# A change to a kernel

A Trainium2 kernel in raw Bass. Each change is traced through the code before it is run; then its result is given, and at the end why.

## The inputs

From the reference program:

~~~python
kernel_name = 'mk_adj_ffn_d1_adj_r2_af7ca8'
~~~

The reference program's inputs, by name, type and shape:

~~~text
x: float32 [16, 512, 128]
adj: int32 [16, 512, 512]
L0_gnn_W: float32 [128, 128]
L0_gnn_a: float32 [1, 256]
L0_ffn_Wr: float32 [128, 8]
L0_ffn_br: float32 [8]
L0_ffn_W1: float32 [8, 128, 256]
L0_ffn_b1: float32 [8, 256]
L0_ffn_W2: float32 [8, 256, 128]
L0_ffn_b2: float32 [8, 128]
L0_ffn_gamma: float32 [128]
L0_ffn_beta: float32 [128]
~~~

## The kernel

This version passes the check below. Parts that the changes do not touch are left out, as marked.

~~~python
from contextlib import ExitStack
import concourse.bass as bass
from concourse import mybir
F32 = mybir.dt.float32
F32R = mybir.dt.float32r
BF16 = mybir.dt.bfloat16
I32 = mybir.dt.int32
U32 = mybir.dt.uint32
ALU = mybir.AluOpType
ACT = mybir.ActivationFunctionType
AX_X = mybir.AxisListType.X
P = 128
MASKED = float(2**53)
ALPHA = 0.2
LN_EPS = 1e-5
CAPACITY_FACTOR = 1.25
TOP_K = 2
def batch_at(half, n):
    h = half + n // 2
    return 2 * h + n % 2, h, n % 2
def gat_moe_kernel(nc, x, adj, gnn_w, gnn_a, w_router, b_router, w1, b1, w2, b2, gamma, beta, out):
    B, N, D = x.shape
    E, _, F = w1.shape
    T = N // P
# ... lines 25 to 28 left out
    assert D == P and N == BANK and T * T == 16 and B % 2 == 0 and B >= 8 and KC == 4
    capacity = float(-(-int(B * N * CAPACITY_FACTOR) // E))
    x_dram = x.rearrange("b (t p) d -> b p t d", t=T)
    out_dram = out.rearrange("b (t p) d -> b p t d", t=T)
    adj_dram = adj.rearrange("b (t p) j -> b p t j", t=T)
    with ExitStack() as ctx:
# ... lines 35 to 38 left out
        def sem(name):
            return ctx.enter_context(nc.semaphore(name))
        x_all = sb("x_all", [P, B, T * D])
        x1_all = sb("x1_all", [P, B, T * D])
        x2t_all = sb("x2t_all", [P, B, N])
# ... lines 44 to 56 left out
        mask = sb("mask", [P, T, N], BF16)
        xnt = sb("xnt", [P, N])
        whx = [sb(f"whx{i}", [P, T, WHX]) for i in range(2)]
        masked_dst = sb("masked_dst", [P, T, N])
        leaky = sb("leaky", [P, T, N])
        logit = sb("logit", [P, T, N])
        prob_t = sb("prob_t", [P, T, N])
# ... lines 64 to 74 left out
        rstd12 = [sb(f"rstd12_{i}", [P, 2, T]) for i in range(2)]
# ... lines 76 to 81 left out
        nb2 = [sb(f"nb2_{i}", [P, T]) for i in range(2)]
# ... lines 83 to 103 left out
        top_w = sb("top_w", [B, 4])
        onehot = sb("onehot", [B, TOP_K, E])
        w_diag = sb("w_diag", [B, B, TOP_K])
        onehot_t = sb("onehot_t", [E, B, TOP_K])
        w_dense_t = sb("w_dense_t", [E, B])
        top_exp = sb("top_exp", [B, 2])
        r_neg = sb("r_neg", [B, 1])
        gate_bc = sb("gate_bc", [P, B * TOP_K])
        b1_sel = sb("b1_sel", [P, FC, B * TOP_K])
        b2_rows = sb("b2_rows", [B, D])
        b2_spread = nc.dram_tensor("b2_spread", [B, D], F32, kind="Internal")
        w1_parts = sb("w1_parts", [P, E, 2, F], F32R)
        w2r = [sb(f"w2r{i}", [P, TOP_K, FC, D]) for i in range(2)]
        w2s = [sb(f"w2s{i}", [P, TOP_K, FC, D]) for i in range(2)]
# ... lines 118 to 124 stand in the diff
            h_exp = early("h_exp", [P, T * D])
            x1_part = early("x1_part", [P, T * D])
        b2_mix = sb("b2_mix", [P, B, D])
        x2t_hi = [sb(f"x2t_hi{i}", [P, N], F32R) for i in range(2)]
        x2t_lo = [sb(f"x2t_lo{i}", [P, N], F32R) for i in range(2)]
        w1_pair = [sb(f"w1_pair{i}", [P, TOP_K, 2, F], F32R) for i in range(2)]
        sb("after_attention", [P, 3 * T * D])
        hidden = [masked_dst, leaky]
        spare = [buf[:].rearrange("p t (u n) -> p (t u) n", u=N // P)[:, q * T:(q + 1) * T, :].rearrange("p t d -> p (t d)")
                 for buf in (logit, prob_t) for q in range(T)]
        zs, zn, out_sb, zg = spare[0:2], spare[2:4], spare[4:6], spare[6]
        banks = psum("banks", [P, 8, BANK])
        tr_ps = banks[:, 0, :]
        dst_ps = banks[:, 1, :]
# ... lines 139 to 149 left out
        s_adj = [sem("adj_loaded0"), sem("adj_loaded1")]
# ... lines 151 to 161 left out
        s_n2 = sem("norm2_bias")
# ... lines 163 to 166 left out
        s_wh = sem("whx_ready")
        s_dst = sem("dst_in_psum")
        s_mask = sem("mask_ready")
        s_md = sem("masked_dst_ready")
        s_shift = sem("row_shift_chain")
        s_leaky = sem("leaky_ready")
        s_logit = sem("logit_ready")
        s_lt = sem("logits_transposed")
        s_prob = sem("probs_ready")
        s_av = sem("attended")
        s_inv = sem("inverse_sums_ready")
        s_hatt = sem("h_att_ready")
        s_hexp = sem("h_exp_ready")
        s_x1 = sem("x1_ready")
# ... lines 181 to 188 stand in the diff
        s_rps = sem("router_psum")
        s_rdve = sem("router_vector")
        s_ract = sem("router_scalar")
        s_idx = sem("top_idx_ready")
        s_b2_row = sem("b2_rows_ready")
        s_b2_out = sem("b2_rows_spread")
        s_b2mix = [sem("b2_mix_loaded0"), sem("b2_mix_loaded1")]
        s_n2e = sem("norm2_end_chain")
        s_pick = [sem("first_w1_copied0"), sem("first_w1_copied1")]
        s_x1b = sem("x1b_ready")
        s_x2e = sem("x2_end_vector_tiles")
        s_x2ea = sem("x2_end_scalar_tiles")
        s_w1raw = sem("w1_raw_loaded")
# ... lines 202 to 226 left out
        def pipeline(engine, step, first, last, lead, lag):
            lo = first + lead + (first + lead) % 2
            hi = last - lag + 1
            hi -= hi % 2
            for i in range(first, lo):
                step(0, i)
            with engine.Fori(lo // 2, hi // 2) as half:
                step(half, 0)
                step(half, 1)
            for i in range(hi, last + 1):
                step(0, i)
        def in_range(half, n, last=B - 1):
            return not isinstance(half, int) or 0 <= 2 * half + n <= last
        s_met = {e.engine: sem(f"waits_met_{name}") for name, e in
                 (("sync", nc.sync), ("gpsimd", nc.gpsimd), ("vector", nc.vector), ("scalar", nc.scalar), ("tensor", nc.tensor))}
        router_steps = {}
# ... lines 243 to 249 stand in the diff
        B2_FIRST = 4
        def past(half, b, k):
            return not isinstance(half, int) or b >= k
        def waits_met(engine):
            engine.sem_inc(s_met[engine.engine], 1)
        def wait_x2(engine, half, b):
            if isinstance(half, int) and b >= END:
                engine.wait_ge(s_x2e, 2 if b == END else 2 + T)
                if b == END:
                    if engine.engine == nc.sync.engine:
# ... lines 260 to 269 stand in the diff
            def load_rows(half, n):
                b, h, par = batch_at(half, n)
                if past(half, b, 2):
                    sp.wait_ge(s_xt_ps, b - 1)
                    waits_met(sp)
                    sp.wait_ge(s_bn1, PAIRS * (b - 1))
                    waits_met(sp)
                sp.dma_start(x_rows[par][:], x_dram[b]).then_inc(s_xr[par], 16)
            def load_x(half, n):
                b, h, par = batch_at(half, n)
                if past(half, b, 2):
# ... lines 281 to 292 stand in the diff
                waits_met(sp)
                sp.wait_ge(s_x1, 2 * b + 2)
                waits_met(sp)
                sp.dma_start(x_all[:, b, :], x2s[par][:]).then_inc(s_x2k[par], 16)
            sp.dma_start(gnn_w_sb[:], gnn_w).then_inc(s_gw, 16)
            sp.dma_start(a_src[:], gnn_a[0:1, 0:D].rearrange("a d -> d a")).then_inc(s_gw, 16)
# ... lines 299 to 307 stand in the diff
            load_x(0, 1)
            def load_small():
                sp.dma_start(beta_less_one[:], beta.rearrange("(a d) -> a d", a=1).to_broadcast([P, D])).then_inc(s_gb, 16)
                sp.dma_start(gamma_bc[:], gamma.rearrange("(a d) -> a d", a=1).to_broadcast([P, D])).then_inc(s_gb, 16)
                sp.dma_start(wr_sb[:], w_router).then_inc(s_rw, 16)
                sp.dma_start(br_sb[:], b_router.rearrange("(a e) -> a e", a=1).to_broadcast([B, E])).then_inc(s_rw, 16)
# ... lines 314 to 321 stand in the diff
                    load_rows(half, n + 4)
                if in_range(half, n + 3) and past(half, n + 3, 2):
                    load_x(half, n + 3)
            step(0, -1)
            step(0, 0)
            step(0, 1)
            load_small()
            pipeline(sp, step, 2, LAST, LEAD + FIRST - 2, LAG)
            for b in range(B - 3, B):
                keep_x2(0, b)
            def load_w1(b):
                par = b % 2
                if b >= 2:
# ... lines 335 to 346 left out
            sp.wait_ge(s_x2t_ps, B)
            for par in range(2):
                sp.wait_ge(s_x2k[par], 16 * (B // 2))
# ... lines 350 to 365 left out
            for t in range(T):
                sp.wait_ge(s_o_last, t + 1)
                sp.dma_start(out_dram[B - 1, :, t, :], out_sb[1][:, t * D:(t + 1) * D]).then_inc(s_out_last, 16)
            sp.wait_ge(s_out_last, 16 * T)
            sp.wait_ge(s_store[0], 16 * (B // 2))
            sp.wait_ge(s_store[1], 16 * (B // 2 - 1))
        @block.gpsimd
        def _(pool):
            nc.gpsimd.memset(ident[:], 0.0).then_inc(s_ident, 1)
            pool.wait_ge(s_ident, 1)
            nc.gpsimd.affine_select(out=ident[:], in_=ident[:], compare_op=ALU.not_equal, fill=1.0, base=0,
                                    pattern=[[-1, P]], channel_multiplier=1).then_inc(s_const, 1)
            nc.gpsimd.memset(minus_half[:], -0.5).then_inc(s_const, 1)
# ... lines 379 to 384 stand in the diff
                first = in_range(half, n)
                second = in_range(half, n - NORM_LAG, END - 1)
                kinds = slice(0 if first else 1, 2 if second else 1)
                bn, rstd = bn12[par], rstd12[par]
                if past(half, b, 1):
                    pool.wait_ge(s_norm, base)
                if first:
                    if past(half, b, 2):
                        pool.wait_ge(s_wh, T * (b - 1))
                    pool.wait_ge(s_bn1, PAIRS * b + PAIRS)
                if second:
                    b2n = b - NORM_LAG
# ... lines 397 to 404 stand in the diff
                                        ALU.add).then_inc(s_norm, 1)
                if second:
                    nc.gpsimd.tensor_scalar(nm2[:], bn[:, 1, :, 1], -1.0, 0.0, ALU.mult, ALU.add).then_inc(s_n2, 1)
                pool.wait_ge(s_norm, base + 1)
                nc.gpsimd.tensor_tensor(rstd[:, kinds, :], var12[:, kinds, :],
                                        minus_half[:].unsqueeze(1).to_broadcast([P, 2, T])[:, kinds, :],
                                        ALU.pow).then_inc(s_norm, 1)
                if second:
                    pool.wait_ge(s_norm, base + 2)
                    pool.wait_ge(s_n2, 2 * b2n + 1)
                    nc.gpsimd.tensor_tensor(nb2[par][:], nm2[:], rstd[:, 1, :], ALU.mult).then_inc(s_n2, 1)
            def row_shifts(half, n):
                b, h, par = batch_at(half, n)
# ... lines 418 to 422 left out
                waits_met(pool)
                nc.gpsimd.tensor_scalar(src_alpha[:], src, ALPHA, 0.0, ALU.mult, ALU.add).then_inc(s_shift, 1)
                pool.wait_ge(s_md, T * b + T)
                nc.gpsimd.tensor_tensor(z_max[:], src, dst_max[:], ALU.add).then_inc(s_shift, 1)
                pool.wait_ge(s_shift, base + 2)
                waits_met(pool)
                nc.gpsimd.tensor_scalar(z_alpha[:], z_max[:], ALPHA, 0.0, ALU.mult, ALU.add).then_inc(s_shift, 1)
                nc.gpsimd.tensor_scalar(z_pos[:], z_max[:], 0.0, 1.0 - ALPHA, ALU.max, ALU.mult).then_inc(s_shift, 1)
                pool.wait_ge(s_shift, base + 4)
                nc.gpsimd.tensor_tensor(row_max[:], z_pos[:], z_alpha[:], ALU.add).then_inc(s_shift, 1)
# ... lines 433 to 435 left out
            def norm2_before_last():
                pool.wait_ge(s_n2, 2 * END)
                pool.wait_ge(s_mv2, T)
                nc.gpsimd.tensor_scalar(veps2[:], mv2[0][:, :, 1], LN_EPS, 1.0, ALU.add, ALU.mult).then_inc(s_n2e, 1)
                nc.gpsimd.tensor_scalar(nm2[:], mv2[0][:, :, 0], -1.0, 0.0, ALU.mult, ALU.add).then_inc(s_n2e, 1)
                pool.wait_ge(s_n2e, 2)
                nc.gpsimd.tensor_tensor(rstd2[0][:], veps2[:], minus_half[:], ALU.pow).then_inc(s_n2e, 1)
                pool.wait_ge(s_n2e, 3)
                nc.gpsimd.tensor_tensor(nb2_end[:], nm2[:], rstd2[0][:], ALU.mult).then_inc(s_n2e, 1)
            def norm2_last_tile(t):
                if t == 0:
                    pool.wait_ge(s_n2e, 4)
                pool.wait_ge(s_mv2, T + t + 1)
                nc.gpsimd.tensor_scalar(veps2[:, t:t + 1], mv2[1][:, t, 1:2], LN_EPS, 1.0, ALU.add, ALU.mult).then_inc(s_n2e, 1)
                pool.wait_ge(s_n2e, 5 + 2 * t)
                nc.gpsimd.tensor_tensor(rstd2[1][:, t:t + 1], veps2[:, t:t + 1], minus_half[:, t:t + 1],
                                        ALU.pow).then_inc(s_n2e, 1)
            def step(half, n):
                if in_range(half, n + 2, END - 1 + NORM_LAG):
# ... lines 455 to 465 stand in the diff
            pool.wait_ge(s_gb, 32)
            nc.gpsimd.tensor_scalar(beta_less_one[:], beta_less_one[:], -1.0, 1.0, ALU.add, ALU.mult).then_inc(s_const, 1)
            pool.wait_ge(s_const, 4)
            pool.wait_ge(s_idx, 1)
            e = pool.value_load(top_idx[0:1, 1:2], min_val=0, max_val=E - 1)
            pool.wait_ge(s_w1lo, 2)
            nc.gpsimd.tensor_copy(w1_pair[0][:, 1], w1_parts[:, e]).then_inc(s_pick[1], 1)
            pool.wait_ge(s_b2_row, 1)
            nc.gpsimd.dma_start(b2_spread[:, :], b2_rows[:]).then_inc(s_b2_out, 16)
            pool.wait_ge(s_b2_out, 16)
            for i, part in enumerate((slice(0, B2_FIRST), slice(B2_FIRST, B))):
                nc.gpsimd.dma_start(b2_mix[:, part, :], b2_spread[part, :].rearrange("(a b) d -> a b d", a=1).to_broadcast(
                    [P, part.stop - part.start, D])).then_inc(s_b2mix[i], 16)
            def norm3(half, n):
# ... lines 480 to 486 left out
                waits_met(pool)
                nc.gpsimd.tensor_scalar(veps3[:], mv3[par][:, :, 1], LN_EPS, 1.0, ALU.add, ALU.mult).then_inc(s_pch3, 1)
                nc.gpsimd.tensor_scalar(nm3[:], mv3[par][:, :, 0], -1.0, 0.0, ALU.mult, ALU.add).then_inc(s_pch3, 1)
# ... lines 490 to 492 left out
                nc.gpsimd.tensor_tensor(nb3[par][:], nm3[:], rstd3[par][:], ALU.mult).then_inc(s_pch3, 1)
# ... lines 494 to 496 left out
            pipeline(pool, step2, 0, B - 2, 4, 3)
# ... lines 498 to 500 left out
            for t in range(T):
                pool.wait_ge(s_mv3_last, t + 1)
                nc.gpsimd.tensor_scalar(veps3[:, t:t + 1], mv3[par][:, t, 1:2], LN_EPS, 1.0, ALU.add,
                                        ALU.mult).then_inc(s_pow_last, 1)
# ... lines 505 to 508 left out
        def _(dve):
# ... lines 510 to 518 left out
            def stats1(half, n):
# ... lines 520 to 523 left out
                waits_met(dve)
# ... lines 525 to 527 left out
            def make_mask(half, n):
                b, h, par = batch_at(half, n)
                dve.wait_ge(s_adj[par], 16 * h + 16)
                if past(half, b, 1):
                    dve.wait_ge(s_md, T * b)
                waits_met(dve)
                nc.vector.tensor_scalar(mask[:], adj_sb[par][:], 0.0, -MASKED, ALU.is_le, ALU.mult).then_inc(s_mask, 1)
            def masked_max(half, n, t):
                b, h, par = batch_at(half, n)
                if t == 0:
                    dve.wait_ge(s_mask, b + 1)
# ... lines 539 to 544 left out
                waits_met(dve)
                nc.vector.tensor_tensor_reduce(out=masked_dst[:, t, :], in0=mask[:, t, :], in1=dst_ps, scale=1.0,
                                               scalar=-3e38, op0=ALU.add, op1=ALU.max,
                                               accum_out=dst_max[:, t:t + 1]).then_inc(s_md, 1)
            def logits(half, n, t):
# ... lines 550 to 555 left out
                nc.vector.scalar_tensor_tensor(out=logit[:, t, :], in0=masked_dst[:, t, :],
                                               scalar=shift_pos[:, t:t + 1], in1=leaky[:, t, :],
                                               op0=ALU.add, op1=ALU.max).then_inc(s_logit, 1)
# ... lines 559 to 564 left out
            def residual_pos(half, n):
                b, h, par = batch_at(half, n)
                dve.wait_ge(s_x[par], 16 * h + 16)
                if past(half, b, 1):
                    dve.wait_ge(s_x1, 2 * b)
                dve.wait_ge(s_hatt, T * b + T)
                waits_met(dve)
                nc.vector.scalar_tensor_tensor(out=x1_part[:], in0=h_att[:].rearrange("p t d -> p (t d)"), scalar=0.0,
                                               in1=x_all[:, b, :], op0=ALU.max, op1=ALU.add).then_inc(s_x1, 1)
            def residual_neg(half, n):
                b, h, par = batch_at(half, n)
                dve.wait_ge(s_hexp, b + 1)
                dve.wait_ge(s_x1, 2 * b + 1)
                waits_met(dve)
                nc.vector.scalar_tensor_tensor(out=x1_all[:, b, :], in0=h_exp[:], scalar=1.0, in1=x1_part[:],
                                               op0=ALU.min, op1=ALU.add).then_inc(s_x1, 1)
            def aggregate2(half, b, par):
                dve.wait_ge(s_bn2e, T)
                for t in range(T):
                    nc.vector.bn_aggr(mv2[par][:, t, :], bn2[:, t, :]).then_inc(s_mv2, 1)
            def stats2(half, n):
                b, h, par = batch_at(half, n)
                dve.wait_ge(s_x1, 2 * b + 2)
                if past(half, b, 2):
                    dve.wait_ge(s_n2, 2 * (b - 1))
                waits_met(dve)
                for t in range(0, T, 2):
                    nc.vector.bn_stats(bn12[1 - par][:, 1, t:t + 2, :].rearrange("p t k -> p (t k)"),
                                       x1_all[:, b, t * D:(t + 2) * D].rearrange("p (t d) -> p d t", t=2)).then_inc(s_bn2, 1)
            def stats2_before_last():
# ... lines 595 to 612 stand in the diff
                dve.wait_ge(s_n2e, 3)
                for t in range(1, T, 2):
                    tile = slice(t * D, (t + 1) * D)
                    nc.vector.tensor_scalar(x2s[0][:, tile], x1_all[:, END, tile], mv2[0][:, t, 0:1], rstd2[0][:, t:t + 1],
                                            ALU.subtract, ALU.mult).then_inc(s_x2e, 1)
            def scale_x2_last(t):
                tile = slice(t * D, (t + 1) * D)
                if t == 0:
                    dve.wait_ge(s_x2t_ps, END)
                    dve.wait_ge(s_x2k[1], 16 * (END // 2))
                dve.wait_ge(s_n2e, 6 + 2 * t)
                nc.vector.tensor_scalar(x2s[1][:, tile], x1_all[:, B - 1, tile], mv2[1][:, t, 0:1], rstd2[1][:, t:t + 1],
                                        ALU.subtract, ALU.mult).then_inc(s_x2e, 1)
            def split_w1_lo(part):
                es = slice(part * E // 2, (part + 1) * E // 2)
                dve.wait_ge(s_w1hi, part + 1)
                nc.vector.tensor_tensor(w1_parts[:, es, 1, :], w1_parts[:, es, 1, :].bitcast(F32),
                                        w1_parts[:, es, 0, :].bitcast(F32), ALU.subtract).then_inc(s_w1lo, 1)
            def step(half, n):
                if in_range(half, n):
                    masked_max(half, n, 2)
                if in_range(half, n - 2, B - 2):
                    residual_pos(half, n - 2)
                if in_range(half, n):
                    masked_max(half, n, 3)
                if in_range(half, n - 2, B - 2):
                    residual_neg(half, n - 2)
                if in_range(half, n - 2, END - 1):
                    stats2(half, n - 2)
                if in_range(half, n + 3):
# ... lines 643 to 650 stand in the diff
                    invert_sums(half, n - 1)
                if in_range(half, n):
                    logits(half, n, 1)
                if in_range(half, n):
                    logits(half, n, 2)
                if in_range(half, n + 1):
                    masked_max(half, n + 1, 0)
                if in_range(half, n + 1):
                    masked_max(half, n + 1, 1)
                if in_range(half, n):
                    logits(half, n, 3)
            stats1(0, 0)
            stats1(0, 1)
            make_mask(0, 0)
# ... lines 665 to 667 left out
            step(0, 0)
            split_w1_lo(0)
            step(0, 1)
            split_w1_lo(1)
            pipeline(dve, step, 2, B - 2, LEAD + FIRST - 2, (B - 1) - (LAST + 1 - LAG))
# ... lines 673 to 685 left out
            def residual_pos_tile(t):
                b, tile = B - 1, slice(t * D, (t + 1) * D)
# ... lines 688 to 690 left out
                nc.vector.scalar_tensor_tensor(out=x1_part[:, tile], in0=h_att[:, t, :], scalar=0.0,
                                               in1=x_all[:, b, tile], op0=ALU.max, op1=ALU.add).then_inc(s_x1, 1)
            def residual_neg_tile(t):
                b, tile = B - 1, slice(t * D, (t + 1) * D)
                dve.wait_ge(s_hexp, b + t + 1)
                dve.wait_ge(s_x1, 2 * b + 2 * t + 1)
                nc.vector.scalar_tensor_tensor(out=x1_all[:, b, tile], in0=h_exp[:, tile], scalar=1.0,
                                               in1=x1_part[:, tile], op0=ALU.min, op1=ALU.add).then_inc(s_x1, 1)
            def stats_tile(t):
                b, tile = B - 1, slice(t * D, (t + 1) * D)
                dve.wait_ge(s_x1, 2 * b + 2 * t + 2)
                if t == 0:
                    dve.wait_ge(s_mv2, T)
                nc.vector.bn_stats(bn2[:, t, :], x1_all[:, b, tile]).then_inc(s_bn2e, 1)
            def aggregate_tile(t):
                dve.wait_ge(s_bn2e, T + t + 1)
                nc.vector.bn_aggr(mv2[1][:, t, :], bn2[:, t, :]).then_inc(s_mv2, 1)
# ... lines 708 to 714 stand in the diff
            invert_sums(0, B - 2)
            logits(0, B - 1, 1)
            logits(0, B - 1, 2)
            residual_pos(0, B - 2)
            logits(0, B - 1, 3)
            residual_neg(0, B - 2)
            stats2_before_last()
# ... lines 722 to 728 stand in the diff
            aggregate_tile(0)
            invert_tile(2)
            residual_pos_tile(1)
            residual_neg_tile(1)
            stats_tile(1)
            aggregate_tile(1)
            invert_tile(3)
            residual_pos_tile(2)
            residual_neg_tile(2)
            scale_x2_before_last()
            stats_tile(2)
            aggregate_tile(2)
            residual_pos_tile(3)
# ... lines 742 to 751 left out
            def row_softmax(src, dst, s, n_act):
                link(nc.vector.reduce_max(s[:, 0:1], src, AX_X))
                link(nc.vector.tensor_scalar(s[:, 1:2], s[:, 0:1], -1.0, None, ALU.mult))
                dve.wait_ge(s_ract, n_act)
                link(nc.vector.reciprocal(s[:, 3:4], s[:, 2:3]))
                link(nc.vector.tensor_scalar(dst, r_exp[:], s[:, 3:4], None, ALU.mult))
# ... lines 758 to 762 left out
            link(nc.vector.scalar_tensor_tensor(out=r_logit[:], in0=r_ps[0:B, 0:E], scalar=1.0 / N, in1=br_sb[:],
                                                op0=ALU.mult, op1=ALU.add))
            link(nc.vector.reduce_max(r_s1[:, 0:1], r_logit[:], AX_X))
            link(nc.vector.tensor_scalar(r_s1[:, 1:2], r_s1[:, 0:1], -1.0, None, ALU.mult))
# ... lines 767 to 770 left out
            link(nc.vector.tensor_scalar(r_weight[:], r_exp[:], r_s1[:, 3:4], None, ALU.mult))
# ... lines 772 to 774 left out
            link(nc.vector.tensor_scalar(r_scale[:], r_scale[:], capacity / N, 1.0, ALU.mult, ALU.min))
            link(nc.vector.tensor_tensor(r_scaled[:], r_weight[:], r_scale[:], ALU.mult))
            link(nc.vector.max(top_val[:], r_scaled[:]))
            nc.vector.max_index(top_idx[:], top_val[:], r_scaled[:]).then_inc(s_idx, 1)
            link(nc.vector.tensor_scalar(r_neg[:], top_val[:, 0:1], -1.0, None, ALU.mult))
# ... lines 780 to 788 left out
            link(nc.vector.tensor_scalar(top_w[:, 0:1], top_exp[:, 1:2], 1.0, r_s2[:, 3:4], ALU.subtract, ALU.mult))
# ... lines 790 to 794 left out
            link(nc.vector.tensor_scalar(top_w[:, 0:1], top_w[:, 1:2], 1.0, None, ALU.add))
            link(nc.vector.reciprocal(top_w[:, 2:3], top_w[:, 0:1]))
            link(nc.vector.tensor_tensor(top_w[:, 3:4], top_w[:, 2:3], top_w[:, 1:2], ALU.mult))
            for k in range(TOP_K):
                link(nc.vector.tensor_scalar(w_diag[:, :, k], ident[0:B, 0:B], top_w[:, 2 + k:3 + k], None, ALU.mult))
# ... lines 800 to 806 left out
            link(nc.vector.tensor_tensor(onehot_t[:], onehot_t[:],
                                         gate_bc[0:E].rearrange("e (b k) -> e b k", k=TOP_K), ALU.mult))
            link(nc.vector.tensor_tensor(w_dense_t[:], onehot_t[:, :, 0], onehot_t[:, :, 1], ALU.add))
# ... lines 810 to 812 left out
            def add_b2(half, n):
# ... lines 814 to 816 left out
                nc.vector.tensor_tensor(x_all[:, b, :].rearrange("p (t d) -> p t d", t=T),
                                        x_all[:, b, :].rearrange("p (t d) -> p t d", t=T),
                                        b2_mix[:, b, :].unsqueeze(1).to_broadcast([P, T, D]), ALU.add).then_inc(s_x2b, 1)
            def add_beta(half, n):
                b, h, par = batch_at(half, n)
                nc.vector.tensor_tensor(x1_all[:, b, :].rearrange("p (t d) -> p t d", t=T),
                                        x1_all[:, b, :].rearrange("p (t d) -> p t d", t=T),
                                        beta_less_one[:].unsqueeze(1).to_broadcast([P, T, D]), ALU.add).then_inc(s_x1b, 1)
            def sum_z(half, n):
# ... lines 826 to 830 left out
                waits_met(dve)
                nc.vector.tensor_tensor(zs[par], y_ps[par], x_all[:, b, :], ALU.add).then_inc(s_z, 1)
            def stats3(half, n):
# ... lines 834 to 837 left out
                waits_met(dve)
                for t in range(T):
                    nc.vector.bn_stats(bn3[:, t, :], zs[par][:, t * D:(t + 1) * D]).then_inc(s_bn3, 1)
            def aggregate3(half, n):
# ... lines 842 to 845 left out
                waits_met(dve)
                for t in range(T):
                    nc.vector.bn_aggr(mv3[par][:, t, :], bn3[:, t, :]).then_inc(s_mv3, 1)
            def scale_gamma(half, n):
# ... lines 850 to 853 left out
                waits_met(dve)
                nc.vector.tensor_tensor(zg.rearrange("p (t d) -> p t d", t=T), zn[par].rearrange("p (t d) -> p t d", t=T),
                                        gamma_bc[:].unsqueeze(1).to_broadcast([P, T, D]), ALU.mult).then_inc(s_zg, 1)
            def finish(half, n):
# ... lines 858 to 862 left out
                waits_met(dve)
                nc.vector.tensor_tensor(out_sb[par], zg, x1_all[:, b, :], ALU.add).then_inc(s_o, 1)
            dve.wait_ge(s_gb, 32)
            for par in range(2):
                dve.wait_ge(s_x2k[par], 16 * (B // 2))
# ... lines 868 to 891 left out
            pipeline(dve, step2, 0, B - 3, 4, 2)
            def gamma_tile(t):
                par, tile = 1, slice(t * D, (t + 1) * D)
                nc.vector.scalar_tensor_tensor(out=zn[par][:, tile], in0=last_y_ps[t], scalar=mv3[par][:, t, 0:1],
                                               in1=gamma_bc[:], op0=ALU.subtract, op1=ALU.mult).then_inc(s_zg_last, 1)
            def out_tile(t):
                b, par, tile = B - 1, 1, slice(t * D, (t + 1) * D)
# ... lines 899 to 903 left out
                nc.vector.scalar_tensor_tensor(out=out_sb[par][:, tile], in0=zn[par][:, tile],
                                               scalar=rstd3[par][:, t:t + 1], in1=x1_all[:, b, tile], op0=ALU.mult,
                                               op1=ALU.add).then_inc(s_o_last, 1)
# ... lines 907 to 939 left out
        def _(act):
# ... lines 941 to 946 left out
            def copy_wh(half, n):
# ... lines 948 to 955 left out
                waits_met(act)
                for t in range(T):
                    nc.scalar.activation(whx[par][:, t, 0:D + 2], wh_ps[:, t, 0:D + 2], ACT.Copy,
                                         scale=rstd12[par][:, 0, t:t + 1]).then_inc(s_wh, 1)
            def leaky_part(half, n, t):
# ... lines 961 to 965 left out
                nc.scalar.activation(leaky[:, t, :], masked_dst[:, t, :], ACT.Identity,
                                     bias=shift_neg[:, t:t + 1], scale=ALPHA).then_inc(s_leaky, 1)
            def normalize(half, n):
                b, h, par = batch_at(half, n)
                act.wait_ge(s_inv, b + 1)
                if past(half, b, 1):
                    act.wait_ge(s_hexp, b)
                    act.wait_ge(s_x1, 2 * b - 1)
                for t in range(T):
                    nc.scalar.activation(h_att[:, t, :], av_ps[:, t, 0:D], ACT.Copy,
                                         scale=inv_sum[:, t:t + 1]).then_inc(s_hatt, 1)
            def exp_h(half, n):
                b, h, par = batch_at(half, n)
                act.wait_ge(s_hatt, T * b + T)
                if past(half, b, 1):
                    act.wait_ge(s_x1, 2 * b)
                nc.scalar.activation(h_exp[:], h_att[:].rearrange("p t d -> p (t d)"), ACT.Exp).then_inc(s_hexp, 1)
            def last_normalize(t):
                b = B - 1
                if t == 0:
                    act.wait_ge(s_hexp, b)
                    act.wait_ge(s_x1, 2 * b)
                act.wait_ge(s_inv, b + t + 1)
                nc.scalar.activation(h_att[:, t, :], last_av_ps[t][:, 0:D], ACT.Copy,
                                     scale=inv_sum[:, t:t + 1]).then_inc(s_hatt, 1)
                act.wait_ge(s_hatt, T * b + t + 1)
                nc.scalar.activation(h_exp[:, t * D:(t + 1) * D], h_att[:, t, :], ACT.Exp).then_inc(s_hexp, 1)
            def probs(half, n, t):
                b, h, par = batch_at(half, n)
                act.wait_ge(s_lt, T * b + t + 1)
# ... lines 996 to 1012 stand in the diff
                from_ps = dst_ps if isinstance(half, int) and b == END else tr_ps
                nc.scalar.activation(x2t_all[:, b, :], from_ps, ACT.Copy,
                                     accum_out=x2_sum[:, bass.ds(b, 1)]).then_inc(s_x2t, 1)
            def split_w1_hi(part):
                es = slice(part * E // 2, (part + 1) * E // 2)
                act.wait_ge(s_w1raw, 16)
                nc.scalar.copy(w1_parts[:, es, 0, :], w1_parts[:, es, 1, :].bitcast(F32)).then_inc(s_w1hi, 1)
# ... lines 1020 to 1027 stand in the diff
                    leaky_part(half, n, 1)
                if in_range(half, n + 1):
                    copy_wh(half, n + 1)
                if in_range(half, n):
                    leaky_part(half, n, 2)
                if in_range(half, n):
                    probs(half, n, 0)
                if in_range(half, n - 3, END - 2):
                    copy_x2t(half, n - 3)
                if in_range(half, n):
                    leaky_part(half, n, 3)
                if in_range(half, n - 1, B - 2):
                    normalize(half, n - 1)
                if in_range(half, n):
                    probs(half, n, 1)
                if in_range(half, n):
                    probs(half, n, 2)
                if in_range(half, n - 1, B - 2):
                    exp_h(half, n - 1)
                if in_range(half, n):
                    probs(half, n, 3)
# ... lines 1049 to 1061 left out
            leaky_part(0, 0, 2)
            probs(0, 0, 0)
            leaky_part(0, 0, 3)
            split_w1_hi(0)
            probs(0, 0, 1)
            probs(0, 0, 2)
            split_w1_hi(1)
            probs(0, 0, 3)
            pipeline(act, step, 1, B - 2, LEAD + FIRST - 1, (B - 1) - (LAST + 1 - LAG))
            def scale_x2_before_last():
                act.wait_ge(s_x2t_ps, END - 1)
                act.wait_ge(s_x2k[0], 16 * (END // 2))
                act.wait_ge(s_n2e, 4)
                for t in range(0, T, 2):
# ... lines 1076 to 1082 stand in the diff
            normalize(0, B - 2)
            probs(0, B - 1, 0)
            leaky_part(0, B - 1, 3)
# ... lines 1086 to 1092 stand in the diff
            copy_x2t(0, B - 4)
            last_normalize(2)
            copy_x2t(0, B - 3)
            last_normalize(3)
            scale_x2_before_last()
            copy_x2t(0, B - 2)
            act.wait_ge(s_mask, B)
            split_hi(0, 0)
            split_hi(0, 1)
            act.wait_ge(s_rdve, router_steps["shifted"])
            nc.scalar.activation(r_exp[:], r_logit[:], ACT.Exp, bias=r_s1[:, 1:2],
                                 accum_out=r_s1[:, 2:3]).then_inc(s_ract, 1)
            act.wait_ge(s_x2t_ps, B)
            nc.scalar.copy(x2t_all[:, B - 1, :], tr_ps).then_inc(s_x2t, 1)
# ... lines 1107 to 1111 left out
            nc.scalar.activation(r_exp[:], r_scaled[:], ACT.Exp, bias=r_neg[:],
                                 accum_out=r_s2[:, 2:3]).then_inc(s_ract, 1)
            nc.scalar.activation(top_exp[:], top_val[:, 0:TOP_K], ACT.Exp, bias=r_neg[:]).then_inc(s_ract, 1)
# ... lines 1115 to 1118 left out
            def norm_z(half, n):
# ... lines 1120 to 1123 left out
                waits_met(act)
                for t in range(T):
                    tile = slice(t * D, (t + 1) * D)
                    nc.scalar.activation(zn[par][:, tile], zs[par][:, tile], ACT.Identity, bias=nb3[par][:, t:t + 1],
                                         scale=rstd3[par][:, t:t + 1]).then_inc(s_zn, 1)
            def apply_gelu(half, n):
# ... lines 1130 to 1132 left out
                for kc in range(KC):
                    k, c = kc // FC, kc % FC
                    act.wait_ge(s_hid_ps, KC * b + kc + 1)
                    nc.scalar.activation(hidden[par][:, kc, :], hid_ps[kc], ACT.Gelu,
                                         bias=b1_sel[:, c, bass.ds(b * TOP_K + k, 1)]).then_inc(s_hid, 1)
            def scale_w2(half, n):
# ... lines 1139 to 1142 left out
                for k in range(TOP_K):
                    nc.scalar.activation(w2s[par][:, k], w2r[par][:, k], ACT.Copy,
                                         scale=gate_bc[:, bass.ds(b * TOP_K + k, 1)]).then_inc(s_w2, 1)
# ... lines 1146 to 1159 left out
            pipeline(act, step2, 0, B - 3, 4, 2)
# ... lines 1161 to 1165 left out
        def _(pe):
            def warm_up(times):
                for _ in range(times):
                    nc.tensor.matmul(lt_ps[0], ones[:], whx[0][:].rearrange("p t n -> p (t n)")[:, 0:N],
# ... lines 1170 to 1198 left out
            def transpose_x2(half, n):
# ... lines 1200 to 1213 left out
                for t in range(T):
                    last = nc.tensor.transpose(into[:, t * P:(t + 1) * P], x2s[par][:, t * D:(t + 1) * D], ident[:])
                last.then_inc(s_x2t_ps, 1)
# ... lines 1217 to 1239 left out
            def step(half, n):
                if in_range(half, n - 3, END - 2):
                    transpose_x2(half, n - 3)
                if in_range(half, n):
                    transpose_logits(half, n, 0)
                if in_range(half, n + 1):
                    spread_dst(half, n + 1)
                if in_range(half, n):
                    transpose_logits(half, n, 1)
                if in_range(half, n):
                    transpose_logits(half, n, 2)
                if in_range(half, n + 2):
                    transpose_x(half, n + 2)
                if in_range(half, n):
                    attend(half, n, 0)
                if in_range(half, n):
                    transpose_logits(half, n, 3)
                if in_range(half, n):
                    attend(half, n, 1)
                if in_range(half, n):
                    attend(half, n, 2)
                if in_range(half, n + 2):
                    project(half, n + 2)
                if in_range(half, n):
                    attend(half, n, 3)
# ... lines 1265 to 1289 left out
            pipeline(pe, step, 1, B - 2, LEAD + FIRST - 1, (B - 1) - (LAST + 1 - LAG))
# ... lines 1291 to 1308 left out
            for t in range(T):
                pe.wait_ge(s_x2e, 2 + t + 1)
                last = nc.tensor.matmul(r_ps[:, 64:65], x2s[(B - 1) % 2][:, t * D:(t + 1) * D], ones[:, 0:1],
# ... lines 1312 to 1340 left out
            def hidden_part(half, n, between=(None,) * KC):
# ... lines 1342 to 1346 left out
                for kc in range(KC):
# ... lines 1348 to 1352 left out
                    columns = slice(c * P, (c + 1) * P)
# ... lines 1354 to 1396 left out
            pipeline(pe, step2, 0, B - 3, 4, 0)
# ... lines 1398 to 1420 left out
~~~

## The check

Each version is built for the chip and then run in the instruction-level simulator with its race detector on. The run must end, and the outputs must be finite and agree with the reference within bounds. A version can fail by a data race, a semaphore race, a deadlock, NaN or inf, wrong values, a read of memory that it has not written, or a refusal by the build. The simulator fills memory that was never written with NaN and refuses most reads of bytes that still belong to an earlier tile.

## Change 1, to the kernel above

~~~diff
--- before.py
+++ after.py
@@ -118,7 +118,8 @@
         with ExitStack() as attention:
             def early(name, shape, dt=F32):
                 return attention.enter_context(nc.sbuf_tensor(name, shape, dt))
-            adj_sb = [early(f"adj_sb{i}", [P, T, N], I32) for i in range(2)]
+            adj_sb = [early(f"adj_sb{i}", [P, T, N], BF16) for i in range(2)]
+            early("spare", [P, 2, T, N], BF16)
             x_rows = [early(f"x_rows{i}", [P, T, D]) for i in range(2)]
             x2s = [early(f"x2s{i}", [P, T * D]) for i in range(2)]
             h_att = early("h_att", [P, T, D])
@@ -181,8 +182,7 @@
         s_bn2 = sem("bn2_stats")
         s_bn2e = sem("bn2_end_stats")
         s_mv2 = sem("mean_var2")
-        s_x2v = sem("x2_vector_tiles")
-        s_x2a = sem("x2_scalar_tiles")
+        s_x2 = sem("x2_ready")
         s_x2t_ps = sem("x2_transposed")
         s_x2t = sem("x2t_ready")
         s_x2k = [sem("x2_kept0"), sem("x2_kept1")]
@@ -243,7 +243,6 @@
         FIRST, LAST = -4, 16
         LEAD, LAG = 10, 5
         END = B - 2
-        V = 1
         NORM_LAG = 5
         PAIRS = T // 2
         WARM = (0, 4, 4, 8)
@@ -260,10 +259,7 @@
                         waits_met(engine)
                     engine.wait_ge(s_x2ea, 2)
             else:
-                engine.wait_ge(s_x2v, V * b + V)
-                if engine.engine == nc.sync.engine:
-                    waits_met(engine)
-                engine.wait_ge(s_x2a, (T - V) * (b + 1))
+                engine.wait_ge(s_x2, T * b + T)
         block = ctx.enter_context(nc.Block())
         @block.sync
         def _(sp):
@@ -281,12 +277,6 @@
                     sp.wait_ge(s_x[par], 16 * h)
                     waits_met(sp)
                 sp.dma_start(x_all[:, b, :].rearrange("p (t d) -> p t d", t=T), x_dram[b]).then_inc(s_x[par], 16)
-            def load_adj(half, n):
-                b, h, par = batch_at(half, n)
-                if past(half, b, 2):
-                    sp.wait_ge(s_mask, b - 1)
-                    waits_met(sp)
-                sp.dma_start(adj_sb[par][:], adj_dram[b]).then_inc(s_adj[par], 16)
             def keep_x2(half, n):
                 b, h, par = batch_at(half, n)
                 wait_x2(sp, half, b)
@@ -299,9 +289,7 @@
             sp.dma_start(a_dst[:], gnn_a[0:1, D:2 * D].rearrange("a d -> d a")).then_inc(s_gw, 16)
             load_rows(0, 0)
             load_rows(0, 1)
-            load_adj(0, 0)
             load_rows(0, 2)
-            load_adj(0, 1)
             load_rows(0, 3)
             sp.dma_start(w1_parts[:, :, 1, :].bitcast(F32), w1.rearrange("e p f -> p e f")).then_inc(s_w1raw, 16)
             load_x(0, 0)
@@ -314,8 +302,6 @@
                 sp.dma_start(b1_sb[:], b1).then_inc(s_rw, 16)
                 sp.dma_start(b2_sb[:], b2).then_inc(s_rw, 16)
             def step(half, n):
-                if in_range(half, n + 3) and past(half, n + 3, 2):
-                    load_adj(half, n + 3)
                 if in_range(half, n - 3, END - 2):
                     keep_x2(half, n - 3)
                 if in_range(half, n + 4) and past(half, n + 4, 4):
@@ -379,6 +365,25 @@
             nc.gpsimd.iota(expert_iota[:], pattern=[[1, E]], base=0, channel_multiplier=0,
                            allow_small_or_imprecise_dtypes=True).then_inc(s_const, 1)
             pool.wait_ge(s_const, 3)
+            def load_adj(half, n):
+                b, h, par = batch_at(half, n)
+                if past(half, b, 2):
+                    pool.wait_ge(s_mask, b - 1)
+                    waits_met(pool)
+                nc.gpsimd.dma_start(adj_sb[par][:], adj_dram[b]).then_inc(s_adj[par], 16)
+            def scale_x2(half, n):
+                b, h, par = batch_at(half, n)
+                if past(half, b, 2):
+                    pool.wait_ge(s_x2t_ps, b - 1)
+                    waits_met(pool)
+                    pool.wait_ge(s_x2k[par], 16 * h)
+                pool.wait_ge(s_x1, 2 * b + 2)
+                pool.wait_ge(s_n2, 2 * b + 2)
+                waits_met(pool)
+                for t in range(T):
+                    tile = slice(t * D, (t + 1) * D)
+                    nc.gpsimd.tensor_scalar(x2s[par][:, tile], x1_all[:, b, tile], rstd12[1 - par][:, 1, t:t + 1],
+                                            nb2[1 - par][:, t:t + 1], ALU.mult, ALU.add).then_inc(s_x2, 1)
             def norms(half, n):
                 b, h, par = batch_at(half, n)
                 base = 2 * b
@@ -397,8 +402,7 @@
                     if past(half, b2n, 1):
                         pool.wait_ge(s_n2, 2 * b2n)
                     if past(half, b2n, 2):
-                        pool.wait_ge(s_x2v, V * (b2n - 1))
-                        pool.wait_ge(s_x2a, (T - V) * (b2n - 1))
+                        pool.wait_ge(s_x2, T * (b2n - 1))
                     pool.wait_ge(s_bn2, PAIRS * b2n + PAIRS)
                 waits_met(pool)
                 nc.gpsimd.tensor_scalar(var12[:, kinds, :], bn[:, kinds, :, 2], 1.0 / D, LN_EPS, ALU.mult,
@@ -455,11 +459,20 @@
                     norms(half, n + 2)
                 if in_range(half, n):
                     row_shifts(half, n)
+                if in_range(half, n - 3, END - 1):
+                    scale_x2(half, n - 3)
+                if in_range(half, n + 3):
+                    load_adj(half, n + 3)
+            load_adj(0, 0)
+            load_adj(0, 1)
             norms(0, 0)
             norms(0, 1)
+            load_adj(0, 2)
             row_shifts(0, 0)
             norms(0, 2)
-            pipeline(pool, step, 1, LAST, LEAD + FIRST - 1, LAG)
+            load_adj(0, 3)
+            for n in range(1, LAST + 1):
+                step(0, n)
             norm2_before_last()
             for t in range(T):
                 norm2_last_tile(t)
@@ -595,18 +608,6 @@
                 dve.wait_ge(s_x1, 2 * END + 2)
                 for t in range(T):
                     nc.vector.bn_stats(bn2[:, t, :], x1_all[:, END, t * D:(t + 1) * D]).then_inc(s_bn2e, 1)
-            def scale_x2(half, n):
-                b, h, par = batch_at(half, n)
-                if past(half, b, 2):
-                    dve.wait_ge(s_x2t_ps, b - 1)
-                    dve.wait_ge(s_x2k[par], 16 * h)
-                dve.wait_ge(s_n2, 2 * b + 2)
-                waits_met(dve)
-                for t in range(V):
-                    tile = slice(t * D, (t + 1) * D)
-                    nc.vector.tensor_scalar(x2s[par][:, tile], x1_all[:, b, t * D:(t + 1) * D],
-                                            rstd12[1 - par][:, 1, t:t + 1], nb2[1 - par][:, t:t + 1], ALU.mult,
-                                            ALU.add).then_inc(s_x2v, 1)
             def scale_x2_before_last():
                 dve.wait_ge(s_x2t_ps, END - 1)
                 dve.wait_ge(s_x2k[0], 16 * (END // 2))
@@ -643,8 +644,6 @@
                     stats1(half, n + 3)
                 if in_range(half, n + 1):
                     make_mask(half, n + 1)
-                if in_range(half, n - 3, END - 1):
-                    scale_x2(half, n - 3)
                 if in_range(half, n):
                     logits(half, n, 0)
                 if in_range(half, n - 1, B - 2):
@@ -708,7 +707,6 @@
             masked_max(0, B - 1, 2)
             masked_max(0, B - 1, 3)
             residual_pos(0, B - 3)
-            scale_x2(0, B - 4)
             residual_neg(0, B - 3)
             stats2(0, B - 3)
             logits(0, B - 1, 0)
@@ -722,7 +720,6 @@
             aggregate2(0, END, 0)
             invert_tile(0)
             invert_tile(1)
-            scale_x2(0, B - 3)
             residual_pos_tile(0)
             residual_neg_tile(0)
             stats_tile(0)
@@ -996,17 +993,6 @@
                 if past(half, b, 1):
                     act.wait_ge(s_av, T * (b - 1) + t + 1)
                 nc.scalar.activation(prob_t[:, t, :], lt_ps[t % 2], ACT.Exp).then_inc(s_prob, 1)
-            def scale_x2(half, n):
-                b, h, par = batch_at(half, n)
-                if past(half, b, 2):
-                    act.wait_ge(s_x2t_ps, b - 1)
-                    act.wait_ge(s_x2k[par], 16 * h)
-                act.wait_ge(s_x1, 2 * b + 2)
-                act.wait_ge(s_n2, 2 * b + 2)
-                waits_met(act)
-                for t in range(V, T):
-                    nc.scalar.activation(x2s[par][:, t * D:(t + 1) * D], x1_all[:, b, t * D:(t + 1) * D], ACT.Identity,
-                                         bias=nb2[1 - par][:, t:t + 1], scale=rstd12[1 - par][:, 1, t:t + 1]).then_inc(s_x2a, 1)
             def copy_x2t(half, n):
                 b, h, par = batch_at(half, n)
                 act.wait_ge(s_x2t_ps, b + 1)
@@ -1020,8 +1006,6 @@
             def step(half, n):
                 if in_range(half, n + 1):
                     copy_xnt(half, n + 1)
-                if in_range(half, n - 3, END - 1):
-                    scale_x2(half, n - 3)
                 if in_range(half, n):
                     leaky_part(half, n, 0)
                 if in_range(half, n):
@@ -1076,7 +1060,6 @@
                     tile = slice(t * D, (t + 1) * D)
                     nc.scalar.activation(x2s[0][:, tile], x1_all[:, END, tile], ACT.Identity, bias=nb2_end[:, t:t + 1],
                                          scale=rstd2[0][:, t:t + 1]).then_inc(s_x2ea, 1)
-            scale_x2(0, B - 4)
             leaky_part(0, B - 1, 0)
             leaky_part(0, B - 1, 1)
             leaky_part(0, B - 1, 2)
@@ -1086,7 +1069,6 @@
             exp_h(0, B - 2)
             probs(0, B - 1, 1)
             probs(0, B - 1, 2)
-            scale_x2(0, B - 3)
             last_normalize(0)
             probs(0, B - 1, 3)
             last_normalize(1)
~~~

### Trace

1. Hunks in order.
   - `adj_sb` goes from I32 to BF16, with a filler `early("spare", [P, 2, T, N], BF16)`.
   - `s_x2v` and `s_x2a` merge into `s_x2`; `V` goes.
   - `wait_x2` waits on `T * b + T` of `s_x2`.
   - `load_adj` leaves sync for gpsimd.
   - `scale_x2` leaves vector and scalar for gpsimd, all T tiles.
   - `norms` waits on `s_x2`.
   - The pool `step` gains `scale_x2(n - 3)` and `load_adj(n + 3)`; its prologue gains four adj loads; `pipeline` becomes a Python loop.
   - The vector and scalar steps and tails lose their `scale_x2` calls.

2. Constants. N = BANK = 512, P = D = 128, T = 4. `LAST = 16` ends with `norms(18)`, whose second half is `b2n = 13`. The tail's `pool.wait_ge(s_n2, 2 * END)` fits B = 16, END = 14: batches 0..13 give 28.

3. Does the early region keep its layout? Before: two buffers of 4*512*4 = 8192 B, 16384 in all. After: two of 4096 plus 8192 of filler, again 16384. `x_rows`, `x2s` and the rest stay at their offsets. The total is unchanged, so space cannot newly run out.

4. Late tensors overlay the early region. `b2_mix` is 16*128*4 = 8192 B and now covers both adj buffers instead of the first only. `x2t_hi` and `x2t_lo` (4 * 2048) now cover the filler. Is the last adj reader done before `b2_mix` is written? The pool writes it after `s_idx`, `s_b2_row` and the spread DMA. `s_idx` is raised by the vector engine's router chain, which follows mask 15 and its `s_md` consumers. Mask 15 itself waited for adj DMA 15. Both adj buffers are dead by then.

5. Is a DMA from int32 `adj_dram` to BF16 legal? The old DMA from sync wrote an I32 tile, so the source is I32. The Trainium skill's DMA page ties a cast to the GpSimd queue, and the new DMA is issued there. `make_mask` tests `is_le 0.0`; casting an integer to bf16 keeps its sign and zero, so the mask values hold. A bf16 input with a bf16 output is an ordinary vector operand pair.

6. Adj buffer reuse. `load_adj(b)` waits for `s_mask >= b - 1`, i.e. masks 0..b-2, and mask b-2 is the last reader of that parity. For b = 2 the value is 1 and for b = 15 it is 14. The reader waits for `16 * h + 16` per parity; DMA b-2 has fully counted before mask b-2, hence before DMA b is issued. Two in-flight DMAs never share a semaphore.

7. Can the adj loads block the pool for ever? The prologue runs adj 0, adj 1, norms 0 and 1, adj 2 (mask 0, which needs only adj 0 and the vector prologue), `row_shifts(0)`, norms 2, then adj 3, which needs mask 1. Mask 1 is in vector `step(0, 0)`, after `masked_max(0, 3)` and `stats1(3)` and before `logits(0, 0)`. Neither needs a later pool instruction. At step n, adj n+3 needs mask n+1 of vector step n. Before that mask stand `stats2(n-2)`, needing `s_n2 >= 2(n-3)` from pool step n-1, and `stats1(n+3)`. No cycle forms. The last load, b = 15, comes in step 12 and waits for mask 13, in vector step 12.

8. `scale_x2(b)` on the pool, b = n-3. It waits for `s_n2 >= 2b + 2`; `norms(n+2)` in the same step has `b2n = n - 3` and ends with that second increment. n = 3: b = 0, value 2. n = 10: b = 7, value 16. n = 16: b = 13, value 28. `rstd` was already complete at the `s_norm` `base + 2` wait. Cross-core staleness between pool instructions is therefore covered by semaphores, and `x1_all` by `s_x1 >= 2b + 2`.

9. Operands of the new instruction: `x1_all`, `x2s`, `rstd12` and `nb2` are all SBUF F32, with no PSUM involved; the [P, 1] scalars start at partition 0. The engine executes `tensor_scalar` elsewhere with the same two-op form. The arithmetic `x * rstd + nb2` matches the removed scalar-engine form.

10. `x2s[par]` reuse. The wait `s_x2t_ps >= b - 1` covers transpose b-2. `s_x2k[par] >= 16 * h` covers keep b-2, since h keeps of that parity precede b: for b = 13, h = 6, keeps 1..11. For the handover to vector and scalar, batch 14 waits for `END - 1` = 13 transposes (0..12) and 7 even keeps, covering pool batch 12. Batch 15 waits for 14 transposes and 7 odd keeps, covering batch 13.

11. Overwrite of `rstd12[..][:, 1]` and `nb2`. `norms` for b2n waits for `s_x2 >= T * (b2n - 1)`, i.e. scales 0..b2n-2, the last readers of that parity. In pool order, scale b2n-1 was issued one step earlier, so the wait can always be met.

12. Does `transpose_x2(n-3)`, first in the PE step n, now depend on later PE work? Scale n-3 follows `row_shifts(n)`, which needs `masked_max(n, 3)`. That needs dst of n, spread in PE step n-1, and follows `residual_pos(n-2)`, fed by attends of n-2. `norms(n+2)` needs `copy_wh(n)` from scalar step n-1 and stats from vector step n-1. All of it lies before PE step n. Scale n-3 also needs transposes only up to n-5. The PE's hidden wait lines are left out, but this order makes no circle on printed lines.

13. The sync stream. `keep_x2(n-3)` precedes `load_rows(n+4)`. It waits for `scale_x2(n-3)` in pool step n, which needs rows at most n+2, loaded in sync step n-2. The wait `T * b + T` equals the four increments per batch: b = 0 gives 4, b = 13 gives 56. Only the pool increments `s_x2`, in order, so no foreign increment can meet it.

14. The tails. Pool step 15 does norms 17 (b2n = 12), `row_shifts(15)` and scale 12; vector tail `masked_max(0, B - 1, 3)` comes first and feeds it. Step 16 does norms 18 and scale 13 after `stats2(0, B - 3)`. These two replace the removed `B - 4` and `B - 3` calls. The `x2_before_last` work needs transpose 12, which needs scale 12, before the pool's `norm2_before_last`; no circle.

15. Waits lost with the removed blocks. Scalar `normalize` and `exp_h` carry their own `s_x1` waits, vector `stats2` its own `s_n2` and `s_x1` waits, and `residual_neg` its own. With `half` = 0 the Python loop gives `batch_at(0, n)` the right `h` and parity.

16. Weighing. No certain fault emerged. The riskiest new access is the pool's write to `x2s[par]` while the PE and the keep DMA may read it, closed by `pool.wait_ge(s_x2t_ps, b - 1)` and `pool.wait_ge(s_x2k[par], 16 * h)`. The residual doubt is an unseen line, such as a builder limit on the casting DMA. The forecast is that the version passes.

Verdict before the run: it passes the check (chance of passing: 84 in 100).

### Result

The version passed the check.

## Why change 1 passed

A near version deadlocked:

~~~text
DeadlockException: Deadlock detected!
simulate(): machine quiescent with 5 timeline(s) still parked — deadlock:
  Core 0: PL waits for an instruction of its own.
  The program has branches, so an instruction said to be still to come may never run.
  Core 0: PL is stuck at I-1433 (EventSemaphore, just before kernel.py:384): norm2_bias (Sem117) is 2 and must be >= 3. PL I-1448 (TensorScalarPtr, kernel.py:410) would add 1, but comes 11 instructions after this wait, on the same engine; 25 more instructions would add to it.
[cut]
~~~

From that version to this one:

~~~diff
--- before.py
+++ after.py
@@ -120,4 +120,5 @@
                 return attention.enter_context(nc.sbuf_tensor(name, shape, dt))
             adj_sb = [early(f"adj_sb{i}", [P, T, N], BF16) for i in range(2)]
+            early("spare", [P, 2, T, N], BF16)
             x_rows = [early(f"x_rows{i}", [P, T, D]) for i in range(2)]
             x2s = [early(f"x2s{i}", [P, T * D]) for i in range(2)]
@@ -378,5 +379,5 @@
                     pool.wait_ge(s_x2k[par], 16 * h)
                 pool.wait_ge(s_x1, 2 * b + 2)
-                pool.wait_ge(s_n2, 3 * b + 3)
+                pool.wait_ge(s_n2, 2 * b + 2)
                 waits_met(pool)
                 for t in range(T):
~~~

The place where this could most easily have broken is the pool waiting on its own semaphore inside `scale_x2`. Pool step n first runs `norms(n + 2)`. Its second half handles `b2n = n - 3` and adds two increments to `s_n2`, so the total is then 2b + 2 for b = n - 3. `scale_x2(n - 3)` follows on the same engine and waits with `pool.wait_ge(s_n2, 2 * b + 2)`: 2 for b = 0 and 28 for b = 13. That is the highest value already issued, and it covers `nb2`, whose write is the second increment.

The near version wrote `3 * b + 3`. For b = 0 it needs 3 while only 2 increments precede it. The message says exactly this: `norm2_bias` is 2 and must be >= 3, and the next increment comes 11 instructions later on PL. Its count of 1 + 25 remaining increments equals 28 - 2, which fits batches 1 to 13.

The rule comes from the code and the message: an in-order engine cannot be released by its own later instruction. The other differing line, the filler, is not named by the message. The other risk, reuse of `x2s`, is held by the `s_x2t_ps` and `s_x2k` waits. The cast fits the skill's rule that casting DMAs issue from GpSimd.

On a chip. No chip run of this version is shown, and a pass in the simulator leaves that open.

The trace in hindsight. Step 8 decided it: it ran the loop for b = 0, 7 and 13 and found 2, 16 and 28 increments available against the same waits. The near run confirms the value 2 at b = 0. Its 26 outstanding increments also support the B = 16 inferred in step 2.

Steps 4, 7, 12 and 14 rest partly on left-out lines: the router chain's start, the waits of `stats1`, and the hidden PE waits. The pass settles, for the simulator, the doubts in step 16 about the casting DMA and in steps 7 and 12 about a circle between engines.

To carry over. When work moves onto the engine that also produces its inputs, count that engine's own increments issued before each wait, at the first and last trip. A threshold above that count can never be met if no other engine adds to the semaphore.
